# A change to a kernel

A Trainium2 kernel in raw Bass. Each change is traced through the code before it is run; then its result is given, and at the end why.

## The inputs

The reference program's inputs, by name, type and shape:

~~~text
L0_attn_x: float32 [8, 256, 128]
L0_attn_W_in: float32 [256, 128]
L0_attn_W_conv: float32 [128, 1, 4]
L0_attn_b_conv: float32 [128]
L0_attn_W_xproj: float32 [32, 128]
L0_attn_W_dt: float32 [128, 128]
L0_attn_b_dt: float32 [128]
L0_attn_A_log: float32 [128, 16]
L0_attn_ln_gamma: float32 [128]
L0_attn_ln_beta: float32 [128]
L0_attn_W_out: float32 [128, 128]
L0_attn_b_out: float32 [128]
L0_ffn_gate_w: float32 [8, 128]
L0_ffn_gate_up_w: float32 [8, 1024, 128]
L0_ffn_down_w: float32 [8, 128, 512]
~~~

## The kernel

This version passes the check below. Parts that the changes do not touch are left out, as marked.

~~~python
from contextlib import ExitStack
import concourse.bass as bass
from concourse import mybir
ALU = mybir.AluOpType
ACT = mybir.ActivationFunctionType
AX = mybir.AxisListType
F32 = mybir.dt.float32
F32R = mybir.dt.float32r
BF16 = mybir.dt.bfloat16
I32 = mybir.dt.int32
I16 = mybir.dt.int16
U32 = mybir.dt.uint32
P = 128
B, L, D = 8, 256, 128
T = B * L
C = T // P
GROUPS, GC = 4, C // 4
GT = GC * P
E, F, TOPK = 8, 512, 2
FC = F // P
J = TOPK * C
NT = (T * TOPK - E) // P + E
RING = 6
UNROLL = 6
HEAD, TAIL = 6, 3
LOOPS = (NT - TAIL - HEAD) // UNROLL
TURN_AHEAD, DOWN_AFTER = 2, 2
# ... lines 28 to 33 stand in the diff
WCOLS = GU + FC * D
N = 16
TAPS = 4
PAD = TAPS
BLEN = L + PAD
EPS = 1e-5
BC_PARTS = 3
BCR = BC_PARTS * 2 * N
IN_BANK, DECAY_BANK = 2, 4
Z_BANK = 4, 5, 6, 7
DT_BANK, BC_BANK = 6, 7
Y_AFTER = 2
PE_BC_AT, ACT_HI_AT, DVE_LO_AT, PE_DT_AT = 2, 5, 7, 5
ACT_ABS_AT, ACT_RELU_AT, ACT_EXP_AT, ACT_LN_AT = 8, 9, 9, 11
POOL_DELTA_AT, POOL_GATE_AT = 11, 12
ACT_BT_AT, PE_U_AT, ACT_U_AT = 10, 12, 15
Y_BANK = (0, 1, 0, 6)
ROUTER_BANK = 7
ROWS_FROM, ROWS_STEPS = 4, 8
TURN_BANK = 0
LOGITS_BANK = 2
CENTRED_BANK = 6
RAW_AT, HIT_AT, RANK_AT, OTHERS_AT = (7, 2 * C * E), (7, 3 * C * E), (6, 0), (6, C * E)
FAR = -3e38
START_BANK = 7
PIECES = (((0, 0, 2), (0, 2, 4), (1, 0, 4), (2, 0, 4), (3, 0, 4)),
# ... lines 60 to 63 left out
PREFIX_BANK = 1
# ... lines 65 to 76 left out
K_BLOCK = K_TILES + NT * JQ // 2
K_TILE = K_BLOCK + J // 2
K_P = K_TILE + NT
K_SEL = K_P + 1
K_ORDER = K_SEL + 2 * N
K_COLS = K_ORDER + E
# ... lines 83 to 88 left out
assert HEAD + LOOPS * UNROLL == NT - TAIL and UNROLL % RING == 0 and UNROLL % 6 == 0
# ... lines 90 to 99 left out
def tile_steps(engine, step):
    for i in range(HEAD):
        step(i, i % UNROLL, lambda k: (i + k) // RING)
    with engine.Fori(0, LOOPS) as m:
        for u in range(UNROLL):
            step(m * UNROLL + (HEAD + u), (HEAD + u) % UNROLL,
                 lambda k: m * (UNROLL // RING) + (HEAD + u + k) // RING)
    for i in range(NT - TAIL, NT):
        step(i, i % UNROLL, lambda k: (i + k) // RING)
# ... lines 109 to 118 left out
def macaron_block(nc, x_in, experts_in, consts_in, vectors_in, mats_in, out):
    with ExitStack() as ctx:
        def sb(name, shape, dt=F32):
            return ctx.enter_context(nc.sbuf_tensor(name, shape, dt))
        def sem(name):
            return ctx.enter_context(nc.semaphore(name))
        xn_dram = [nc.dram_tensor(f"xn_rows_{l}", (T, D), F32).ap() for l in range(2)]
        c_dram = nc.dram_tensor("c_rows", (GROUPS * N, GT), F32).ap()
        y_dram = [nc.dram_tensor(f"expert_rows_{l}", (TOPK * T, D), F32).ap() for l in range(2)]
        ps = ctx.enter_context(nc.psum_tensor("ps", [P, 8, 512], F32))
        consts = sb("consts", [P, K_COLS])
        vectors = sb("vectors", [P, V_COLS])
        mats = sb("mats", [P, M_COLS])
        ident = consts[:, K_IDENT:K_IDENT + P]
        tri_b = consts[:, K_TRI:K_IOTA].bitcast(BF16)
# ... lines 134 to 159 left out
        xn = sb("xn", [P, C, D])
        xnT = sb("xnT", [P, B, BLEN])
        stats = sb("stats", [P, C, 6])
        mv = sb("mv", [P, C, 2])
        var_e = sb("var_e", [P, C])
        rstd = sb("rstd", [P, C])
        yrstd = sb("yrstd", [P, C])
        var_y = sb("var_y", [P, C])
        shift = sb("shift", [P, C])
        neg_mean = sb("neg_mean", [P, C])
        shared = sb("shared", [P, 8 * GT])
        at_best = sb("at_best", [P, C, E])
        place = sb("place", [P, C, E])
        first = sb("first", [P, C])
        second_lg = sb("second_lg", [P, C, E])
        top = sb("top", [P, TOPK, C, E])
        picked = sb("picked", [P, C + 1, E], BF16)
        prod = sb("prod", [P, TOPK, C, E])
        best = sb("best", [P, TOPK, C])
        ldiff_raw = sb("ldiff_raw", [P, C])
        ldiff = sb("ldiff", [P, C])
        e2 = sb("e2", [P, C])
        den = sb("den", [P, C])
        half_w = sb("half_w", [P, TOPK, C])
        in_order = sb("in_order", [P, 3, C])
# ... lines 185 to 193 stand in the diff
        tile_end = sb("tile_end", [P, E])
        base = sb("base", [P, E])
        slot = sb("slot", [P, C, E])
        slot_of = sb("slot_of", [P, TOPK, C], I16)
        slot_i = sb("slot_i", [P, J], I16)
        slot_row = sb("slot_row", [P, J], I16)
        slot_tile = sb("slot_tile", [P, J], I16)
        JP = J // GROUPS
        PAIRS, PAIRS_G = J // JQ, JP // JQ
        iota_x = consts[:, K_IOTA:K_TILES].bitcast(BF16).rearrange("p (r j) -> p r j", j=JQ)
        tile_x = consts[:, K_TILES:K_BLOCK].bitcast(BF16).rearrange("p (t j) -> p t j", j=JQ)
        block_b = consts[:, K_BLOCK:K_TILE].bitcast(BF16)
        at_row, at_tile = 0, GROUPS * JP * P // 2
        at_ids = at_tile + J * NT // 2
        in_row = shared[:, at_row:at_tile].bitcast(BF16).rearrange("p (a r j) -> p a r j", a=PAIRS, j=JQ)
        in_tile = shared[:, at_tile:at_ids].bitcast(BF16).rearrange("p (a t j) -> p a t j", a=PAIRS, t=NT)
        ids_rhs = shared[:, at_ids:at_ids + J * NT].bitcast(BF16).rearrange(
            "p (v a t j) -> p v a t j", v=2, a=PAIRS, t=NT)
        put_f = sb("put_f", [P, NT])
        put_i = sb("put_i", [P, NT], I32)
        get_i = sb("get_i", [P, NT], I32)
        le_end = sb("le_end", [P, NT, E])
        exp_f = sb("exp_f", [P, NT])
        weights_i = sb("weights_i", [P, NT], I32)
        xg = sb("xg", [P, RING, D])
# ... lines 219 to 221 left out
        ysb = sb("ysb", [P, RING, D])
        ids = sb("ids", [P, NT])
        gate = sb("gate", [P, T])
# ... lines 225 to 234 left out
        bc = sb("bc", [BC_ROWS, T], F32R)
        c_sb = sb("c_sb", [BCR, T])
        bt = sb("bt", [P, 2, GC, N])
        ut = sb("ut", [P, 2, GC, D])
        scaled = sb("scaled", [P, 2, GC, D])
# ... lines 240 to 242 left out
        out_scaled = shared[:, 0:4 * GT].rearrange("p (q t) -> p q t", q=GROUPS)
        bx, hs = [rings[:, 0], rings[:, 1], gelu[:, 0], gelu[:, 1]], rings[:, 2:6]
        consts_in_s, vectors_in_s, mats_in_s = sem("consts_loaded"), sem("vectors_loaded"), sem("mats_loaded")
        consts_rest_s = sem("consts_rest_loaded")
        x_loaded = [sem(f"x_loaded_{g}") for g in range(GROUPS)]
        w_loaded, down_loaded = sem("w_loaded"), sem("down_loaded")
        dve_order, act_order, pool_order = sem("dve_order"), sem("act_order"), sem("pool_order")
        consts_ready = sem("consts_ready")
        setup_mm, setup_copied = sem("setup_mm"), sem("setup_copied")
        xnT_padded = sem("xnT_padded")
        var_ready, rstd_ready, shift_ready = sem("var_ready"), sem("rstd_ready"), sem("shift_ready")
        xn_ready = sem("xn_ready")
        xn_turned, xnT_ready = sem("xn_turned"), sem("xnT_ready")
        xn_stored = [sem(f"xn_stored_{g}") for g in range(GROUPS)]
        gate_centred, centred_copied = sem("gate_centred"), sem("centred_copied")
        logits_ready, ldiff_ready, e2_ready = sem("logits_ready"), sem("ldiff_ready"), sem("e2_ready")
        half_w_ready = sem("half_w_ready")
        picked_ready, prefix_ready = sem("picked_ready"), sem("prefix_ready")
        onehot_ready, onehot_used = sem("onehot_ready"), sem("onehot_used")
        in_tile_ready, rows_ready = sem("in_tile_ready"), sem("rows_ready")
        index_ready, experts_ready = sem("index_ready"), sem("experts_ready")
        gathered = [sem(f"gathered_{r}") for r in range(RING)]
        scattered = [sem(f"scattered_{r}") for r in range(RING)]
        x_turned, xT_ready = sem("x_turned"), sem("xT_ready")
        w_gate_ready, w_up_ready = sem("w_gate_ready"), sem("w_up_ready")
        gate_done, gelu_done = sem("gate_done"), sem("gelu_done")
# ... lines 269 to 275 stand in the diff
            sem("bc_made"), sem("dt_made"), sem("dt_read"), sem("exp_done"), sem("log_done"))
        bc_hi_done, bc_ready = sem("bc_hi_done"), sem("bc_ready")
        cb_added, decay_padded = sem("cb_added"), sem("decay_padded")
        delta_ready, dg_ready = sem("delta_ready"), sem("dg_ready")
        b_spread, decay_ready, sb_decay_ready = sem("b_spread"), sem("decay_ready"), sem("sb_decay_ready")
        sb_decay_padded = sem("sb_decay_padded")
        c_copied, c_stored, c_loaded = sem("c_copied"), sem("c_stored"), [sem(f"c_loaded_{r}") for r in range(C_RING)]
        bt_made, bt_copied, u_turned, u_copied = sem("bt_made"), sem("bt_copied"), sem("u_turned"), sem("u_copied")
        scaled_ready, scaled_turned = sem("scaled_ready"), sem("scaled_turned")
        bx_ready, h_ready, hc_ready, hc_summed = sem("bx_ready"), sem("h_ready"), sem("hc_ready"), sem("hc_summed")
        yT_ready, y_turned, out_done, out_added = sem("yT_ready"), sem("y_turned"), sem("out_done"), sem("out_added")
        router_mm, router_copied = sem("router_mm"), sem("router_copied")
        rows_made, out_rows_made = sem("rows_made"), sem("out_rows_made")
        out_scaled_s = sem("out_scaled")
        yvar_ready, yrstd_ready = sem("yvar_ready"), sem("yrstd_ready")
        stored = sem("stored")
        def spread(ap, axis, shape):
            return ap.unsqueeze(axis).to_broadcast(shape)
        def batch_pair(q):
            return xnT[:, 2 * q:2 * q + 2, PAD:BLEN]
        def y_bank(q):
            if isinstance(q, int):
                return ps[:, 7 - q % 2, :]
            return ps[:, bass.ds(q + 5, 1), :].rearrange("p o t -> p (o t)")
        def next_bank(q):
            if isinstance(q, int):
# ... lines 302 to 307 left out
        def grp(g):
            return slice(g * GC, (g + 1) * GC)
# ... lines 310 to 315 left out
        def _(sp):
            def store_c(q):
                sp.wait_ge(c_copied, q + 1)
                sp.dma_start(c_dram[q * N:(q + 1) * N], c_sb[BCR - N:BCR, group_cols(q)]).then_inc(c_stored, 16)
            def c_rows():
                store_c(0)
                for q in range(GROUPS):
                    sp.wait_ge(c_stored, 16 * (q + 1))
                    for n in range(N):
                        k = q * N + n
                        if n == C_STORE_AT and q + 1 < GROUPS:
                            store_c(q + 1)
                        if k == C_RING - 2:
                            sp.wait_ge(gate_ready, GROUPS)
                        if k >= C_RING:
                            sp.wait_ge(hc_ready, k - C_RING + 1)
                        sp.dma_start(c_row[k % C_RING], c_dram[k:k + 1].to_broadcast([P, GT])
                                     ).then_inc(c_loaded[k % C_RING], 16)
            sp.dma_start(consts[:, 0:K_FIRST], consts_in[:, 0:K_FIRST]).then_inc(consts_in_s, 16)
            for g in range(GROUPS):
                sp.dma_start(x[:, grp(g), :], x_in[:, grp(g), :]).then_inc(x_loaded[g], 16)
            sp.dma_start(consts[:, K_FIRST:K_COLS], consts_in[:, K_FIRST:K_COLS]).then_inc(consts_rest_s, 16)
            for e in range(E):
                sp.dma_start(w_gate_up[:, e, :], experts_in[:, e, 0:GU]).then_inc(w_loaded, 16)
            for l in range(2):
                rows = xn_dram[l].rearrange("(p c) d -> p c d", p=P)
                y_rows = y_dram[l].rearrange("(p k c) d -> p k c d", k=TOPK, p=P)
                for g in range(GROUPS):
                    wait_normalised(sp, 2 * l, g)
                    sp.dma_start(rows[:, grp(g), :], xn[:, grp(g), :]).then_inc(xn_stored[g], 16)
                if l == 0:
                    sp.dma_start(w_down[:], experts_in[:, :, GU:WCOLS]).then_inc(down_loaded, 16)
# ... lines 348 to 363 stand in the diff
                    c_rows()
# ... lines 365 to 370 stand in the diff
            order = [0]
            def chain(ins):
                order[0] += 1
                ins.then_inc(pool_order, 1)
                pool.wait_ge(pool_order, order[0])
            pool.memset(ones_b[:], 1.0)
            pool.memset(ones_f[:], 1.0)
            pool.memset(picked[:, C, :], 0.0)
            pool.memset(neg_one[:], -1.0)
            pool.memset(below[:], 0.0)
            pool.memset(eps[:], EPS)
            pool.memset(xnT[:, :, 0:PAD], 0.0).then_inc(xnT_padded, 1)
            pool.memset(sb_decay[:, :, 0:GT:L], 0.0).then_inc(sb_decay_padded, 1)
            chain(pool.memset(neg_half[:], -0.5))
            def rsqrt(s, g, groups=1):
                v = slice(g * GC, (g + groups) * GC)
                pool.wait_ge(var_ready, s * GROUPS + g + groups)
                pool.tensor_tensor(rstd[:, v], var_e[:, v], neg_half[:, v], ALU.pow).then_inc(rstd_ready, groups)
            def mean_shift(s, g, groups=1):
                v = slice(g * GC, (g + groups) * GC)
                pool.wait_ge(rstd_ready, s * GROUPS + g + groups)
                pool.tensor_tensor(shift[:, v], neg_mean[:, v], rstd[:, v], ALU.mult).then_inc(shift_ready, groups)
            def rsqrt_y(g):
                v = grp(g)
                pool.wait_ge(yvar_ready, g + 1)
                pool.tensor_tensor(yrstd[:, v], var_y[:, v], neg_half[:, v], ALU.pow).then_inc(yrstd_ready, 1)
            def add_output(q):
                pool.wait_ge(out_scaled_s, q + 1)
                pool.tensor_tensor(x[:, grp(q), :].rearrange("p c d -> p (c d)"),
                                   x[:, grp(q), :].rearrange("p c d -> p (c d)"), out_scaled[:, q],
                                   ALU.add).then_inc(out_added, 1)
            def ffn(l):
                t0 = l * NT
                def get(t):
                    r = t % RING
                    if t >= RING:
                        pool.wait_ge(x_turned, t0 + t - RING + 1)
                    pool.indirect_dma_start(
                        out=xg[:, r, :], out_offset=None, in_=xn_dram[l],
                        in_offset=bass.IndirectOffsetOnAxis(ap=get_i[:, t:t + 1].bitcast(U32), axis=0),
                        bounds_check=T - 1, oob_is_err=False).then_inc(gathered[r], 16)
                def put(t):
                    pool.wait_ge(y_ready, t0 + t + 1)
                    pool.indirect_dma_start(
                        out=y_dram[l], in_=ysb[:, t % RING, :], in_offset=None,
                        out_offset=bass.IndirectOffsetOnAxis(ap=put_i[:, t:t + 1].bitcast(U32), axis=0),
                        bounds_check=TOPK * T - 1, oob_is_err=False).then_inc(scattered[t % RING], 16)
# ... lines 418 to 420 left out
                for t in range(RING):
                    get(t)
                for t in range(RING, NT + PUT_AFTER):
# ... lines 424 to 427 left out
            def mamba():
# ... lines 429 to 434 left out
                pool.tensor_tensor(x[:], x[:], spread(out_c[:], 1, [P, C, D]), ALU.add).then_inc(cb_added, 1)
                pool.wait_ge(cb_added, 1)
                def add_delta(q):
                    pool.tensor_tensor(delta[:, group_cols(q)], delta[:, group_cols(q)], soft, ALU.add
# ... lines 439 to 480 left out
        def _(act):
# ... lines 482 to 486 left out
            def normalise(s, g):
                act.wait_ge(shift_ready, (GROUPS if s else 0) + g + 1)
                if s:
                    act.wait_ge(xn_stored[g], 16)
                for c in range(g * GC, (g + 1) * GC):
                    i = nc.scalar.activation(xn[:, c, :], x[:, c, :], ACT.Identity, bias=shift[:, c:c + 1],
                                             scale=rstd[:, c:c + 1])
                i.then_inc(xn_ready, 1)
            def scale_output(q):
                act.wait_ge(yrstd_ready, q + 1)
                act.wait_ge(out_done, q + 1)
                for c in range(GC):
                    i = nc.scalar.activation(out_scaled[:, q, c * P:(c + 1) * P], ps[:, 2 + q, c * P:(c + 1) * P],
                                             ACT.Copy, scale=yrstd[:, q * GC + c:q * GC + c + 1])
                i.then_inc(out_scaled_s, 1)
            def load_table(function, i):
                nc.scalar.activation(table_use[:, i:i + 1], consts[:, 0:1], function)
            def row_ids(l):
                act.wait_ge(in_tile_ready, l + 1)
                nc.scalar.activation(ids_rhs[:, 1], in_tile[:], ACT.Copy, scale=consts[:, K_P:K_P + 1]).then_inc(rows_ready, 1)
# ... lines 507 to 509 left out
            def ffn(l):
# ... lines 511 to 518 left out
                def gate_weights(t, slot):
                    at = act.snap(act_expert[slot % UNROLL], min_val=0, max_val=E - 1) * GU
# ... lines 521 to 547 left out
            def mamba():
# ... lines 549 to 558 left out
                def copy_bt(q, bank):
# ... lines 560 to 562 left out
                    nc.scalar.copy(bt[:, q % 2].rearrange("p c n -> p (c n)"), bank[:, 0:GC * N]).then_inc(bt_copied, 1)
# ... lines 564 to 607 left out
                def scale_u(q, n):
# ... lines 609 to 612 left out
                    for c in range(GC):
# ... lines 614 to 671 left out
            for g in range(GROUPS):
                normalise(0, g)
# ... lines 674 to 686 left out
            for g in range(GROUPS - 1):
                normalise(2, g)
            row_ids(1)
            normalise(2, GROUPS - 1)
# ... lines 691 to 693 left out
        def _(pe):
# ... lines 695 to 697 left out
            def turn_group(s, g):
# ... lines 699 to 705 left out
                for c in range(GC):
                    t = pe.transpose(ps[:, TURN_BANK + g % 2, c * P:(c + 1) * P], rows[:, g * GC + c, :], ident)
                t.then_inc(xn_turned, 1)
            flat_down = w_down[:].rearrange("p e w -> p (e w)")
            def centre_gate():
                pe.matmul(ps[:, CENTRED_BANK, 0:E], consts[:, K_CENTRE:K_CENTRE + P], consts[:, K_GATE:K_GATE + E],
                          start=True, stop=True).then_inc(gate_centred, 1)
            def logits(l, g):
                pe.wait_ge(xnT_ready, 2 * l * GROUPS + g + 1)
                for c in range(GC):
                    at = 2 * g + c // 2, PAD + (c % 2) * P
                    m = pe.matmul(ps[:, LOGITS_BANK, (g * GC + c) * E:(g * GC + c + 1) * E],
# ... lines 718 to 737 left out
            def setup():
# ... lines 739 to 742 left out
                pe.matmul(ps[:, SETUP_BANK[1], 0:P], consts[:, K_CENTRE:K_CENTRE + P], out_g[:],
# ... lines 744 to 746 left out
            def ffn(l):
                t0 = l * NT
                def turn_x(t, slot, n):
                    r = slot % RING
                    pe.wait_ge(gathered[r], (l * PER_SLOT[r] + n + 1) * 16)
# ... lines 752 to 783 left out
                def weights_at(slot, width):
                    return pe.snap(weights_reg[slot % UNROLL], min_val=0, max_val=E - 1) * width
# ... lines 786 to 807 left out
            def mamba():
# ... lines 809 to 847 left out
                def turned_b(q, bank):
                    for c in range(GC):
# ... lines 850 to 852 left out
                def turn_u(q):
                    pe.wait_ge(dg_ready, q + 1)
                    for c in range(GC):
# ... lines 856 to 874 left out
                def turn_scaled(q, n):
                    pe.wait_ge(scaled_ready, turned_before(q, n) + 1)
                    pe.wait_ge(h_ready, q * N + n - 3)
                    for c in range(GC):
# ... lines 879 to 939 left out
                def y_rows(q):
                    pe.wait_ge(yT_ready, q + 1)
                    for c in range(GC):
                        m = pe.transpose(ps[:, Y_BANK[q], c * P:(c + 1) * P], y_chunk(q, c), ident)
                    m.then_inc(y_turned, 1)
                def through_w_out(q):
                    for c in range(GC):
# ... lines 947 to 954 left out
                def through_out_gate(q):
                    for c in range(q * GC, (q + 1) * GC):
                        m = pe.matmul(ps[:, ROUTER_BANK, (C + c) * E:(C + c + 1) * E], y_chunk(q, c % GC), out_gate[:, 0:E],
# ... lines 958 to 1014 left out
        def _(dve):
            order = [0]
            def chain(ins):
                order[0] += 1
                ins.then_inc(dve_order, 1)
                dve.wait_ge(dve_order, order[0])
            def statistics(rows, g, ready_sem, var=var_e, negate=False):
                for c in range(GC):
                    i = dve.bn_stats(stats[:, g * GC + c, :], rows(c))
                chain(i)
                for c in range(GC):
                    i = dve.bn_aggr(mv[:, g * GC + c, :], stats[:, g * GC + c, :])
                chain(i)
                if negate:
                    dve.tensor_tensor(neg_mean[:, grp(g)], mv[:, grp(g), 0], neg_one[:, grp(g)], ALU.mult)
                dve.tensor_tensor(var[:, grp(g)], mv[:, grp(g), 1], eps[:, grp(g)], ALU.add).then_inc(ready_sem, 1)
            def input_statistics(g, negate=False):
                statistics(lambda c: x[:, g * GC + c, :], g, var_ready, negate=negate)
            def normalise(s, g):
                dve.wait_ge(rstd_ready, s * GROUPS + g + 1)
                if s:
                    dve.wait_ge(xn_stored[g], 16)
                for c in range(g * GC, (g + 1) * GC):
                    i = dve.tensor_scalar(xn[:, c, :], x[:, c, :], mv[:, c, 0:1], rstd[:, c:c + 1],
                                          ALU.subtract, ALU.mult)
                i.then_inc(xn_ready, 1)
            def route(l):
# ... lines 1042 to 1045 left out
                def take(rows, k):
                    chain(dve.tensor_reduce(best[:, k], rows, AX.X, ALU.max))
                    chain(dve.tensor_tensor(hit, rows, spread(best[:, k], 2, shape), ALU.is_equal))
                    chain(dve.tensor_tensor(rank, hit, spread(consts[:, K_ORDER:K_ORDER + E], 1, shape), ALU.mult))
                    chain(dve.tensor_reduce(first[:], rank, AX.X, ALU.min))
                    chain(dve.tensor_tensor(top[:, k], rank, spread(first[:], 2, shape), ALU.is_equal))
                dve.wait_ge(logits_ready, GROUPS)
                take(rows, 0)
                chain(dve.scalar_tensor_tensor(out=others, in0=top[:, 0], scalar=FAR, in1=rows,
                                               op0=ALU.mult, op1=ALU.add))
                take(others, 1)
                dve.tensor_tensor(picked[:, 0:C, :], top[:, 0], top[:, 1], ALU.add).then_inc(picked_ready, 1)
# ... lines 1058 to 1062 left out
                counts = ps[:, PREFIX_BANK, C * E:(C + 1) * E]
                with nc.allow_low_precision(reason="whole numbers up to 5000"):
                    chain(dve.tensor_scalar(ntile[:], counts, float(P - 1), None, ALU.add))
                chain(dve.tensor_scalar(ntile[:], ntile[:], -P, None, ALU.bitwise_and))
                chain(dve.tensor_tensor_scan(tile_end[:], ones_f[:], ntile[:], 0.0, ALU.mult, ALU.add))
                chain(dve.tensor_tensor(base[:], tile_end[:], ntile[:], ALU.subtract))
                chain(dve.tensor_tensor(slot[:], spread(base[:], 1, [P, C, E]),
                                        ps[:, PREFIX_BANK, 0:C * E].rearrange("p (c e) -> p c e", e=E), ALU.add))
                chain(dve.tensor_tensor(prod[:], top[:], spread(slot[:], 1, [P, TOPK, C, E]), ALU.mult))
                with nc.allow_low_precision(reason="one term of the sum is not 0, and it is a whole number"):
                    chain(dve.tensor_reduce(slot_of[:], prod[:], AX.X, ALU.add))
                dve.tensor_tensor(slot_i[:, 0:C], slot_of[:, 0], slot_of[:, 1], ALU.min)
                chain(dve.tensor_tensor(slot_i[:, C:J], slot_of[:, 0], slot_of[:, 1], ALU.max))
                dve.tensor_scalar(slot_row[:], slot_i[:], P - 1, None, ALU.bitwise_and)
                chain(dve.tensor_scalar(slot_tile[:], slot_i[:], -P, None, ALU.bitwise_and))
# ... lines 1078 to 1085 left out
                dve.tensor_tensor(ids_rhs[:, 0], in_tile[:], blocks(block_b, NT), ALU.mult)
                for g in range(GROUPS):
                    dve.tensor_tensor(in_row[:, g * PAIRS_G:(g + 1) * PAIRS_G], spread(iota_x, 1, [P, PAIRS_G, P, JQ]),
                                      blocks(slot_row[:, g * JP:(g + 1) * JP], P), ALU.is_equal).then_inc(onehot_ready, 1)
                dve.wait_ge(rstd_ready, (2 * l + 1) * GROUPS)
                dve.tensor_tensor(ldiff[:], ldiff_raw[:], rstd[:], ALU.mult).then_inc(ldiff_ready, 1)
                chain(dve.tensor_tensor(le_end[:], spread(consts[:, K_TILE:K_TILE + NT], 2, [P, NT, E]),
                                        spread(tile_end[:], 1, [P, NT, E]), ALU.is_ge))
                dve.wait_ge(onehot_used, (l + 1) * GROUPS)
                chain(dve.tensor_scalar(put_f[:], ps[:, 4, NT:2 * NT], float(J), float(J * P), ALU.mult, ALU.add))
                chain(dve.tensor_tensor(put_i[:], put_f[:], ps[:, 4, 0:NT], ALU.add))
                dve.tensor_scalar(get_p[:], put_i[:], 1, T - C, ALU.logical_shift_right, ALU.bitwise_and)
                chain(dve.tensor_scalar(get_c[:], put_i[:], C - 1, None, ALU.bitwise_and))
                dve.tensor_tensor(get_i[:], get_p[:], get_c[:], ALU.add).then_inc(index_ready, 1)
                chain(dve.tensor_reduce(exp_f[:], le_end[:], AX.X, ALU.add))
                dve.tensor_scalar(weights_i[:], exp_f[:], float(E - 1), None, ALU.min).then_inc(experts_ready, 1)
            def second_weights(l):
                dve.wait_ge(e2_ready, l + 1)
                for i, relation in enumerate((ALU.is_lt, ALU.is_gt, ALU.is_lt)):
                    dve.tensor_tensor(in_order[:, i], slot_of[:, 0], slot_of[:, 1], relation)
                chain(dve.tensor_scalar(den[:], e2[:], 1.0, None, ALU.add))
                chain(dve.reciprocal(den[:], den[:]))
                dve.tensor_scalar(half_w[:, 0], den[:], 0.5, None, ALU.mult)
                chain(dve.tensor_tensor(half_w[:, 1], den[:], e2[:], ALU.mult))
                chain(dve.tensor_scalar(half_w[:, 1], half_w[:, 1], 0.5, None, ALU.mult))
                dve.tensor_tensor(straight[:], in_order[:, 0:TOPK], half_w[:], ALU.mult)
# ... lines 1112 to 1124 stand in the diff
                dve.wait_ge(vectors_in_s, 16)
                for k in range(TAPS):
                    dve.tensor_scalar(conv_rows[:, k, :], mats[:, M_INX:M_INX + D], vectors[:, V_CONV + k:V_CONV + k + 1],
                                      None, ALU.mult)
                dve.tensor_scalar(out_g[:], mats[:, M_OUT:M_OUT + D], vectors[:, V_GAMMA:V_GAMMA + 1], None, ALU.mult)
                dve.tensor_copy(beta_b[:], vectors[:, V_BETA:V_BETA + 1].to_broadcast([P, P])).then_inc(consts_ready, 1)
            def output_constant():
                dve.wait_ge(setup_mm, 3)
                dve.tensor_tensor(out_c[:], ps[:, SETUP_BANK[2], 0:P], mats[:, M_BOUT:M_BOUT + D], ALU.add
                                  ).then_inc(setup_copied, 1)
            def ffn(l):
                t0 = l * NT
                def read_expert(t, slot):
                    dve.reg_load(dve_expert[slot % UNROLL], weights_i[0:1, bass.ds(t, 1)])
                def up_weights(t, slot):
                    at = dve.snap(dve_expert[slot % UNROLL], min_val=0, max_val=E - 1) * GU
                    if past(t0 + t - W_SLOTS + 1):
                        dve.wait_ge(up_done, t0 + t - W_SLOTS + 1)
                    dve.wait_ge(w_loaded, 16 * E)
                    dve.tensor_copy(w_now[:, slot % W_SLOTS, F:GU], flat_gate_up[:, bass.ds(at + F, F)]).then_inc(w_up_ready, 1)
                def h_act(t, slot):
                    dve.wait_ge(up_done, t0 + t + 1)
                    if past(t0 + t - H_SLOTS + 1):
                        dve.wait_ge(down_done, t0 + t - H_SLOTS + 1)
                    for i, half in enumerate(HALVES):
                        dve.wait_ge(gelu_done, 2 * (t0 + t) + i + 1)
                        dve.tensor_tensor(hact[:, slot % H_SLOTS, half], ps[:, UP_BANK[slot % 2], half],
                                          gelu[:, slot % 2, half], ALU.mult).then_inc(hact_done, 1)
                def y_copy(t, slot, n):
                    r = slot % RING
                    dve.wait_ge(down_done, t0 + t + 1)
                    if past(l * PER_SLOT[r] + n):
                        dve.wait_ge(scattered[r], (l * PER_SLOT[r] + n) * 16)
                    dve.tensor_copy(ysb[:, r, :], ps[:, RESULT_BANK[slot % 2], 0:D]).then_inc(y_ready, 1)
                def step(i, slot, rounds):
                    if within(i + TURN_AHEAD + 1):
                        read_expert(i + TURN_AHEAD + 1, slot + TURN_AHEAD + 1)
                    h_act(i, slot)
                    for lag in lags_of_step(i):
                        y_copy(i - lag, slot - lag, rounds(-lag))
                    if within(i + TURN_AHEAD):
                        up_weights(i + TURN_AHEAD, slot + TURN_AHEAD)
                    if l == 0 and isinstance(i, int) and i == NT - TAIL:
                        setup()
                dve.wait_ge(experts_ready, l + 1)
                for t in range(TURN_AHEAD + 1):
# ... lines 1171 to 1190 stand in the diff
                    m = dve.scalar_tensor_tensor(out=x[:, at, :], in0=hi_rows[g][:, c, :], scalar=row_w[:, 1, at:at + 1],
                                                 in1=x[:, at, :], op0=ALU.mult, op1=ALU.add)
                m.then_inc(x_moved, 1)
            def moved_statistics(i):
                dve.wait_ge(x_moved, i + 1)
                input_statistics(PIECES[0][i][0])
            def mamba():
                def gate_product(q):
                    dve.wait_ge(silu_done, q + 1)
                    dve.wait_ge(z_done, q + 1)
                    dve.tensor_tensor(gate[:, q * GT:(q + 1) * GT], ps[:, Z_BANK[q], :], silu[:, q % 2, :],
                                      ALU.mult).then_inc(gate_ready, 1)
                def bc_lo(q, bank):
# ... lines 1204 to 1219 stand in the diff
                dve.wait_ge(x_moved, len(PIECES[0]))
                gate_product(0)
                input_statistics(PIECES[0][4][0])
                normalise(1, 3)
                gate_product(1)
                bc_lo(0, ps[:, BC_BANK, :])
                dve.wait_ge(gate_ready, 2)
                for bank in range(2):
                    dve.memset(ps[:, DECAY_BANK + bank, 0:GT:L], 0.0).then_inc(decay_padded, 1)
                dve.wait_ge(log_done, 1)
                dve.tensor_tensor(delta[:, 0:GT], delta[:, 0:GT], soft, ALU.add).then_inc(delta_ready, 1)
                dve.wait_ge(delta_ready, 1)
                dve.tensor_tensor(gate[:, 0:GT], gate[:, 0:GT], delta[:, 0:GT], ALU.mult).then_inc(dg_ready, 1)
                def y_add(q, bank=None):
                    dve.wait_ge(hc_summed, (q + 1) * N)
                    at = xnT[:, bass.ds(q * 2, 2), PAD:BLEN]
                    dve.tensor_tensor(y_cols(q), (y_bank(q) if bank is None else bank).rearrange("p (b t) -> p b t", b=2), at,
                                      ALU.add).then_inc(yT_ready, 1)
                def b_times_input(q, n, bank=B_BANK):
                    if n not in PLAIN:
                        return
                    dve.wait_ge(b_spread, plain_before(q, n) + 1)
                    if n % 2 and bank == B_BANK:
                        to = row = ps[:, S_BANK + side(n), :]
                    else:
                        if bank == B_BANK and past(q * N + n - 3):
                            dve.wait_ge(h_ready, q * N + n - 3)
                        to, row = bx[1 if n == 1 else side(n)], ps[:, bank, :]
                    dve.tensor_tensor(to, row, gate[:, bass.ds(q * GT, GT)],
                                      ALU.mult).then_inc(bx_ready, 1)
                def scan(q, n, first):
                    k = q * N + n
                    if n in TURNED:
                        dve.wait_ge(scaled_turned, turned_before(q, n) + 1)
                    else:
                        dve.wait_ge(bx_ready, plain_before(q, n) + 1)
                    dve.wait_ge(sb_decay_ready if n % 2 else decay_ready, halves_before(q, n) + 1)
                    kept = sb_decay[:, side(n), :] if n % 2 else ps[:, DECAY_BANK + side(n), :]
                    added = ps[:, S_BANK + side(n), :] if n % 2 else bx[side(n)]
                    if first and n == 1:
                        added = bx[1]
                    if not first:
                        dve.wait_ge(hc_ready, k - 3)
                    dve.tensor_tensor_scan(hs[:, n % 4, :], kept, added, 0.0, ALU.mult, ALU.add).then_inc(h_ready, 1)
# ... lines 1264 to 1269 stand in the diff
                scan(0, 0, True)
                scan(0, 1, True)
                gate_product(2)
                gate_product(3)
                dve.wait_ge(h_ready, 2)
                b_times_input(0, 2)
                for n in range(2, N):
                    if n == N - 1:
                        scan(0, n, False)
                        dve.wait_ge(dg_ready, 2)
                    b_times_input((n + 1) // N, (n + 1) % N)
                    prepare(0, n)
                    if n < N - 1:
                        scan(0, n, n < 4)
                with dve.Fori(1, GROUPS - 1) as q:
                    for n in range(N):
                        if n == N - 1:
                            scan(q, n, False)
                            dve.wait_ge(dg_ready, q + 2)
                        b_times_input(q + (n + 1) // N, (n + 1) % N)
                        prepare(q, n)
                        if n < N - 1:
                            scan(q, n, False)
                        if n == Y_AFTER:
                            y_add(q - 1, next_bank(q))
# ... lines 1295 to 1306 left out
                y_statistics(2)
                y_statistics(3)
                dve.wait_ge(out_rows_made, GROUPS)
                dve.wait_ge(rows_made, ROWS_STEPS)
                dve.wait_ge(router_copied, 2)
                shape = [P, C, E]
                chain(dve.tensor_tensor(deviation[:], var_e[:], rstd[:], ALU.mult))
                chain(dve.tensor_tensor(row_part[:], ps[:, ROUTER_BANK, 0:C * E].rearrange("p (c e) -> p c e", e=E),
                                        spread(deviation[:], 2, shape), ALU.mult))
                chain(dve.tensor_tensor(row_part[:], row_part[:], spread(out_gate[:, E:2 * E], 1, shape), ALU.add))
                dve.wait_ge(yrstd_ready, GROUPS)
                chain(dve.tensor_tensor(out_part[:], ps[:, ROUTER_BANK, C * E:2 * C * E].rearrange("p (c e) -> p c e", e=E),
                                        spread(yrstd[:], 2, shape), ALU.mult))
                chain(dve.tensor_tensor(in_psum(*RAW_AT), row_part[:], out_part[:], ALU.add))
            def output_statistics(g):
                dve.wait_ge(out_added, g + 1)
                input_statistics(g, True)
            dve_expert = [dve.alloc_register(f"dve_expert_{r}") for r in range(UNROLL)]
            dve.wait_ge(xnT_padded, 1)
            for g in range(GROUPS):
                dve.wait_ge(x_loaded[g], 16)
                input_statistics(g, True)
            dve.wait_ge(consts_rest_s, 16)
            dve.wait_ge(xnT_padded, 1)
            route(0)
            ffn(0)
# ... lines 1333 to 1340 stand in the diff
    import numpy as np
    k = np.zeros((P, K_COLS), np.float32)
    i = np.arange(P)
    def halved(rows):
        bits = np.ascontiguousarray(np.broadcast_to(rows, (P, rows.shape[-1])), np.float32).view(np.uint32) >> 16
        return bits.astype(np.uint16).view(np.float32)
    k[:, K_TRI:K_IOTA] = halved((i[:, None] < i[None, :]).astype(np.float32))
    k[:, K_IOTA:K_TILES] = halved(np.repeat(np.arange(P), JQ))
    k[:, K_TILES:K_BLOCK] = halved(np.repeat(P * np.arange(NT), JQ))
    k[:, K_BLOCK:K_TILE] = halved(np.arange(J))
    k[:, K_CENTRE:K_CENTRE + P] = np.eye(P) - 1.0 / P
    k[:, K_IDENT:K_IDENT + P] = np.eye(P)
    k[:, K_TILE:K_TILE + NT] = P * np.arange(NT)
    k[:, K_P] = i - P
    k[:, K_ORDER:K_ORDER + E] = np.arange(E) - E
    k[:, K_GATE:K_GATE + E] = gate_w.T
    k[0:2 * 2 * N, K_SEL:K_SEL + 2 * N] = (i[0:2 * 2 * N, None] % (2 * N)) == np.arange(2 * N)
    return k
def kernel(**inputs):
    import numpy as np
    import concourse.bacc as bacc
    from concourse.bass_utils import run_bass_kernel_spmd
    a = {k.split("_", 2)[2]: np.asarray(v) for k, v in inputs.items()}
    col = lambda v: v.reshape(P, -1)
    gu = a["gate_up_w"].transpose(2, 0, 1)
    dn = a["down_w"].reshape(E, D, FC, P).transpose(3, 0, 2, 1).reshape(P, E, FC * D)
    arrays = {
        "x_rows": a["x"].reshape(C, P, D).transpose(1, 0, 2),
        "experts": np.concatenate([gu, dn], axis=2),
        "consts": _constants(a["gate_w"]),
        "vectors": np.concatenate([col(a["b_conv"]), col(a["b_dt"]), col(a["ln_gamma"]), col(a["ln_beta"]),
                                   a["W_conv"].reshape(D, TAPS), a["A_log"]], axis=1),
        "mats": np.concatenate([a["W_in"][:D], a["W_in"][D:].T, a["W_dt"].T, a["W_out"].T,
                                np.broadcast_to(a["b_out"], (P, D))] + [a["W_xproj"].T] * BC_PARTS, axis=1),
# ... lines 1375 to 1383 left out
~~~

## The check

Each version is built for the chip and then run in the instruction-level simulator with its race detector on. The run must end, and the outputs must be finite and agree with the reference within bounds. A version can fail by a data race, a semaphore race, a deadlock, NaN or inf, wrong values, a read of memory that it has not written, or a refusal by the build. The simulator fills memory that was never written with NaN and refuses most reads of bytes that still belong to an earlier tile.

## Change 1, to the kernel above

~~~diff
--- before.py
+++ after.py
@@ -28,6 +28,7 @@
 X_SLOTS, W_SLOTS, H_SLOTS = 3, 3, 3
 assert TURN_AHEAD == 2 and DOWN_AFTER == 2 and TURN_AHEAD < TAIL and DOWN_AFTER <= HEAD
 PUT_AFTER = RING + TURN_AHEAD + DOWN_AFTER
+LEAST_TILES = T * TOPK // P
 PER_SLOT = tuple(len(range(r, NT, RING)) for r in range(RING))
 HALVES = slice(0, F // 2), slice(F // 2, F)
 GU = 2 * F
@@ -185,9 +186,9 @@
         straight = sb("straight", [P, TOPK, C])
         crossed = sb("crossed", [P, TOPK, C])
         row_w = sb("row_w", [P, TOPK, C])
-        below = sb("below", [P, RING * max(PER_SLOT)])
-        lo_tiles = sb("lo_tiles", [P, RING])
-        lo_count = sb("lo_count", [P, RING], I32)
+        below = sb("below", [P, TOPK, RING * max(PER_SLOT)])
+        tiles_in = sb("tiles_in", [P, TOPK, RING])
+        row_count = sb("row_count", [P, TOPK, RING], I32)
         get_p = sb("get_p", [P, NT], I32)
         get_c = sb("get_c", [P, NT], I32)
         ntile = sb("ntile", [P, E], I16)
@@ -269,7 +270,8 @@
         up_done, hact_done = sem("up_done"), sem("hact_done")
         down_done, y_ready = sem("down_done"), sem("y_ready")
         y_loaded = [[sem(f"y_loaded_{l}_{i}") for i in range(len(PIECES[l]))] for l in range(2)]
-        lo_known, lo_landed, lo_loaded, lo_added = sem("lo_known"), sem("lo_landed"), sem("lo_loaded"), sem("lo_added")
+        rows_known, lo_loaded, lo_added = sem("rows_known"), sem("lo_loaded"), sem("lo_added")
+        rows_landed = sem("rows_landed")
         x_moved = sem("x_moved")
         conv_done, z_done, silu_done, gate_ready = sem("conv_done"), sem("z_done"), sem("silu_done"), sem("gate_ready")
         bc_made, dt_made, dt_read, exp_done, log_done = (
@@ -348,16 +350,18 @@
                     sp.wait_ge(gathered[RING - 1], 16)
                     sp.dma_start(mats[:], mats_in).then_inc(mats_in_s, 16)
                     sp.dma_start(vectors[:], vectors_in).then_inc(vectors_in_s, 16)
-                sp.wait_ge(lo_known, l + 1)
-                counts = [sp.value_load(lo_count[0:1, r:r + 1], min_val=16 * (l * PER_SLOT[r] + 1),
-                                        max_val=16 * (l + 1) * PER_SLOT[r]) for r in range(RING)]
-                for r in range(RING):
-                    sp.wait_ge(scattered[r], counts[r])
-                sp.sem_inc(lo_landed, 1)
-                sp.wait_ge(lo_landed, l + 1)
+                sp.wait_ge(rows_known, l + 1)
+                def rows_of(k):
+                    least = [len(range(r, LEAST_TILES, RING)) if k else 1 for r in range(RING)]
+                    counts = [sp.value_load(row_count[0:1, k, r:r + 1], min_val=16 * (l * PER_SLOT[r] + least[r]),
+                                            max_val=16 * (l + 1) * PER_SLOT[r]) for r in range(RING)]
+                    for r in range(RING):
+                        sp.wait_ge(scattered[r], counts[r])
+                    sp.sem_inc(rows_landed, 1)
+                    sp.wait_ge(rows_landed, TOPK * l + k + 1)
+                rows_of(0)
                 sp.dma_start(lo_rows, y_rows[:, 0]).then_inc(lo_loaded, 16)
-                for r in range(RING):
-                    sp.wait_ge(scattered[r], 16 * (l + 1) * PER_SLOT[r])
+                rows_of(1)
                 for i, (g, a, b) in enumerate(PIECES[l]):
                     sp.dma_start(hi_rows[g][:, a:b], y_rows[:, 1, g * GC + a:g * GC + b]).then_inc(y_loaded[l][i], 16)
                 if l == 0:
@@ -365,6 +369,8 @@
             for i, (g, a, b) in enumerate(PIECES[1]):
                 sp.wait_ge(x_moved, len(PIECES[0]) + i + 1)
                 sp.dma_start(out[:, g * GC + a:g * GC + b, :], x[:, g * GC + a:g * GC + b, :]).then_inc(stored, 16)
+            for r in range(RING):
+                sp.wait_ge(scattered[r], 16 * 2 * PER_SLOT[r])
             sp.wait_ge(stored, 16 * len(PIECES[1]))
         @block.gpsimd
         def _(pool):
@@ -1112,13 +1118,15 @@
                 chain(dve.tensor_tensor(crossed[:], in_order[:, 1:1 + TOPK], half_w[:], ALU.mult))
                 dve.tensor_tensor(row_w[:, 0], straight[:, 0], straight[:, 1], ALU.add)
                 dve.tensor_tensor(row_w[:, 1], crossed[:, 0], crossed[:, 1], ALU.add).then_inc(half_w_ready, 1)
-            def count_lo_tiles(l):
-                chain(dve.tensor_scalar(below[:, 0:NT], consts[:, K_TILE:K_TILE + NT], base[:, E - 1:E], None, ALU.is_lt))
-                chain(dve.tensor_reduce(lo_tiles[:], below[:].rearrange("p (m r) -> p r m", r=RING), AX.X, ALU.add))
+            def count_tiles(l):
+                for k, end in enumerate((base, tile_end)):
+                    i = dve.tensor_scalar(below[:, k, 0:NT], consts[:, K_TILE:K_TILE + NT], end[:, E - 1:E], None, ALU.is_lt)
+                chain(i)
+                chain(dve.tensor_reduce(tiles_in[:], below[:].rearrange("p k (m r) -> p k r m", r=RING), AX.X, ALU.add))
                 for r in range(RING):
-                    i = dve.tensor_scalar(lo_count[:, r:r + 1], lo_tiles[:, r:r + 1], 16.0, 16.0 * l * PER_SLOT[r],
+                    i = dve.tensor_scalar(row_count[:, :, r], tiles_in[:, :, r], 16.0, 16.0 * l * PER_SLOT[r],
                                           ALU.mult, ALU.add)
-                i.then_inc(lo_known, 1)
+                i.then_inc(rows_known, 1)
             def setup():
                 dve.tensor_copy(sel_r[:], consts[:, K_SEL:K_SEL + 2 * N])
                 dve.wait_ge(mats_in_s, 16)
@@ -1171,20 +1179,21 @@
                     read_expert(t, t)
                 for t in range(TURN_AHEAD):
                     up_weights(t, t)
-                count_lo_tiles(l)
+                count_tiles(l)
                 second_weights(l)
                 tile_steps(dve, step)
                 y_copy(NT - 1, (NT - 1) % UNROLL, (NT - 1) // RING)
-            def add_lo(l):
+            def add_lo(l, i):
+                g, a, b = PIECES[l][i]
                 dve.wait_ge(half_w_ready, l + 1)
                 dve.wait_ge(lo_loaded, 16 * (l + 1))
-                for c in range(C):
+                for c in range(g * GC + a, g * GC + b):
                     m = dve.scalar_tensor_tensor(out=x[:, c, :], in0=lo_rows[:, c, :], scalar=row_w[:, 0, c:c + 1],
                                                  in1=x[:, c, :], op0=ALU.mult, op1=ALU.add)
                 m.then_inc(lo_added, 1)
             def add_hi(l, i):
                 g, a, b = PIECES[l][i]
-                dve.wait_ge(lo_added, l + 1)
+                dve.wait_ge(lo_added, l * len(PIECES[0]) + i + 1)
                 dve.wait_ge(y_loaded[l][i], 16)
                 for c in range(a, b):
                     at = g * GC + c
@@ -1204,16 +1213,20 @@
                     dve.wait_ge(bc_hi_done, q + 1)
                     part = bc[0:2 * N, group_cols(q)]
                     dve.tensor_tensor(part, bank[0:2 * N], part.bitcast(F32), ALU.subtract).then_inc(bc_ready, 1)
-                add_lo(0)
-                output_constant()
+                add_lo(0, 0)
+                add_lo(0, 1)
                 add_hi(0, 0)
                 add_hi(0, 1)
+                output_constant()
                 moved_statistics(1)
+                add_lo(0, 2)
+                normalise(1, 0)
                 add_hi(0, 2)
-                normalise(1, 0)
+                add_lo(0, 3)
                 moved_statistics(2)
                 add_hi(0, 3)
                 normalise(1, 1)
+                add_lo(0, 4)
                 moved_statistics(3)
                 add_hi(0, 4)
                 normalise(1, 2)
@@ -1264,6 +1277,8 @@
                 def prepare(q, n):
                     if n == DVE_LO_AT:
                         bc_lo(q + 1, next_bank(q))
+                for r in range(RING):
+                    dve.wait_ge(scattered[r], 16 * PER_SLOT[r])
                 dve.wait_ge(dg_ready, 1)
                 b_times_input(0, 0)
                 b_times_input(0, 1, PREP_BANK)
@@ -1333,8 +1348,10 @@
             mamba()
             route(1)
             ffn(1)
-            add_lo(1)
+            add_lo(1, 0)
             for i in range(len(PIECES[1])):
+                if i + 1 < len(PIECES[1]):
+                    add_lo(1, i + 1)
                 add_hi(1, i)
 _INS = ["x_rows", "experts", "consts", "vectors", "mats"]
 def _constants(gate_w):
~~~

### Trace

**1. Hunks in order.**
- Constant `LEAST_TILES` = 4096 // 128 = 32.
- `below` becomes [P, 2, 42]. `tiles_in` and `row_count` become [P, 2, 6], one half per row kind.
- Semaphores: `rows_known` and `rows_landed` replace `lo_known` and `lo_landed`.
- SP: `rows_of(0)` precedes the low-row load and `rows_of(1)` precedes the high-row loads. The full wait on `scattered` is gone there and stands at the kernel's end.
- DVE: `count_tiles` counts against both `base` and `tile_end`.
- DVE: `add_lo(l, i)` works by piece, so `lo_added` rises once per piece.
- DVE in `mamba`: new interleaving, `output_constant` later, and a full wait on `scattered` before `dg_ready`.
- Final loop: low pieces run one ahead of high pieces.

**2. Sizes.** NT = 4088 // 128 + 8 = 31 + 8 = 39. PER_SLOT is (7, 7, 7, 6, 6, 6), so `RING * max(PER_SLOT)` = 42. The growth is 42 + 6 + 6 words per partition, which is small. The loop splits 39 as 6 + 30 + 3.

**3. Is `below` fully written before the reduce?** The tensor_scalars write columns 0:39 for k = 0 and 1. Columns 39:42 of both halves come from `pool.memset(below[:], 0.0)`, which covers the new shape. Pool increments `xnT_padded` on a later memset, and DVE waits on it before its first work. No byte is left as NaN.

**4. Are the new operands legal?** The rearranged input is [P, 2, 6, 7] with steps 42, 1, 6: partition plus three dims, like `prod[:]` in the same kind of reduce. Output `tiles_in[:]` is [P, 2, 6] in F32, so no low-precision case arises. `row_count[:, :, r]` and `tiles_in[:, :, r]` are both [P, 2] with step 6. The pointer scalars `base[:, 7:8]` and `tile_end[:, 7:8]` are F32 and begin at partition 0 like the other operands. `chain(i)` follows the second compare. The Trainium skill describes the Vector queue as strict FIFO, and the wait on the last instruction stands between the writes and the reduce, which is the form `statistics` uses. The reduce is chained before the six conversions, and the last of these carries `rows_known`.

**5. Do the counts have the right meaning?** `slot_i` places the smaller slot in the low half. A token's two experts differ, so its smaller slot belongs to an expert below 7 and lies under `base[7]`. Every larger slot lies under `tile_end[7]`. Tile t holds a row only if 128·t < `tile_end[7]`. With a total of 36 tiles, slots 0 to 5 each count 6, and tiles 36, 37, 38 are excluded. Their `put_i` stays J·P = 4096, above `bounds_check=TOPK * T - 1` = 4095, so they write no row. The high load needs nothing from them.

**6. Can a count leave the `value_load` bounds?** At least 4096 rows need 32 tiles. For r = 0 and 1, `range(r, 32, 6)` has 6 members; for the other slots it has 5. The maximum of 39 tiles gives PER_SLOT. For l = 1, r = 0 the range is 16·13 to 16·14. For k = 0, 2048 low rows fill at least 16 tiles, so each slot has at least one. The bounds hold for both layers.

**7. Can a wait on `scattered[r]` be filled by two DMAs in flight?** The Trainium skill (DMA page) warns that a shared semaphore can reach 16·n from the partial increments of two transfers. Here `y_copy` for round n waits `scattered[r] >= (l * PER_SLOT[r] + n) * 16` before writing `ysb`. `put` then waits `y_ready`. So the put of tile t + 6 follows completion of tile t, and each multiple of 16 belongs to finished transfers.

**8. `rows_landed`.** SP increments and waits at 1 and 2 for l = 0, then 3 and 4 for l = 1: `TOPK * l + k + 1`. It is the only incrementer shown. The sequence agrees.

**9. Which reads of the trailing scatters lose their order?** Tiles past `tile_end` still read `ysb` and `put_i`. Route(1) rewrites `put_i`. The new DVE loop waits for 16·PER_SLOT = 112 or 96 on each slot inside `mamba`, ahead of `route(1)`. Pool issues all its puts in `ffn(0)` before its `mamba`, and the DVE copies that feed them precede this point, so no cycle forms. `ysb` reuse in layer 1 waits in `y_copy`. At the end, SP waits 16·2·PER_SLOT, so nothing stays outstanding.

**10. Does the earlier high load hit a buffer in use?** `hi_rows[g]` is now written while up to seven padding tiles may still be in PE, ACT and DVE. If it shared bytes with `gelu`, `hact` or `w_now`, this would race. The definitions of `hi_rows`, `lo_rows`, `rings` and `c_row` are left out. No printed line shows such sharing, so this stays a risk and not a finding. The same holds for `c_row` against `ysb`: SP reaches `c_rows` without the full wait.

**11. WAR on `row_count`.** SP loads both halves for l = 0 before issuing the high loads. DVE waits every `y_loaded[0][i]` in `add_hi`, well before `count_tiles(1)`. That orders the rewrite.

**12. Piece order, layer 0.** `add_lo(0,0)` and `add_lo(0,1)` bring `lo_added` to 2; `add_hi` waits for 1 and 2. `moved_statistics(1)` waits `x_moved` 2 and reads group 0, columns 0:4, covered by pieces 0 and 1. `add_lo(0,2)` then gives 3, and `add_hi(0,2)` waits for 3. `add_lo(0,3)` gives 4 before `add_hi(0,3)`, and `add_lo(0,4)` gives 5 before `add_hi(0,4)`. Each high add names the same 2 or 4 columns as its low add. All 16 columns are covered once.

**13. Does any early stage read an unfinished `x`?** `normalise(1, 0)` reads group 0 only, after both its pieces, and needs `rstd_ready` 5, which follows group 0's variance. `normalise(1, 1)` follows piece 2 and its statistics. Low rows of groups 2 and 3 are now read after `normalise(1, 0)` writes `xn` group 0. Even a same-index overlay of `lo_rows` on `xn` would be consumed by group first; the actual place is unseen.

**14. `output_constant` later.** It waits `setup_mm` 3, produced by PE from DVE's earlier `setup()`. The `add_hi` calls moved ahead wait only on DMAs and DVE's own counts, so no cycle appears. Pool's read of `out_c` has its waits in omitted lines; the producer's increment is unchanged.

**15. Layer 1.** `add_lo(1,0)` makes `lo_added` 6, `add_lo(1,1)` makes 7, and `add_hi(1,0)` waits for 6. The last trip adds no low piece, and its wait equals 5 + len(PIECES[1]), already reached. SP stores piece i after `x_moved`, while DVE's low adds touch later pieces. The list for layer 1 is omitted, but it already had to cover `x` for `add_hi` and the stores.

**16. Weighing.** No printed line yields a fault. The riskiest new access is the high-row load issued before the padding scatters end. On the DRAM side, the `tile_end` count through `rows_of(1)` closes it; on the SBUF side it rests on unseen layouts. The `put_i` reuse is closed by the DVE wait on `scattered`. The forecast is a pass, with a data race on an aliased `hi_rows` or `c_row` as the main alternative.

Verdict before the run: it passes the check (chance of passing: 73 in 100).

### Result

The version passed the check.

## Why change 1 passed

A near version failed with a data race:

~~~text
RaceCondition: Single-core race (core 0)
WRITE(put_i) without proper synchronization with prior op READ(put_i) that updates scattered_5 to 96, but this WRITE only waited on scattered_5 >= 80.
Prior Instruction I-819 :  PL DMACopy out=[dt.float32@expert_rows_0_set:[[128, 4096], [1, 128]]] in=[dt.float32@ysb_set+640:[[768, 128], [1, 128]], dt.uint32@put_i_set+35:[[39, 128], [1, 1]], R[Pool_val_4095_817]] queue=qPoolDynamic mode=Copy oob_is_err=False cce_op=AluOpType.bypass single_packet=False ant_dge_precooked=False  update:S[scattered_5]+=16
[cut]
~~~

From that version to this one:

~~~diff
--- before.py
+++ after.py
@@ -353,7 +353,6 @@
                 sp.wait_ge(rows_known, l + 1)
                 def rows_of(k):
-                    least = 1 if k == 0 else LEAST_TILES
-                    counts = [sp.value_load(row_count[0:1, k, r:r + 1],
-                                            min_val=16 * (l * PER_SLOT[r] + len(range(r, least * RING if k == 0 else least, RING))),
+                    least = [len(range(r, LEAST_TILES, RING)) if k else 1 for r in range(RING)]
+                    counts = [sp.value_load(row_count[0:1, k, r:r + 1], min_val=16 * (l * PER_SLOT[r] + least[r]),
                                             max_val=16 * (l + 1) * PER_SLOT[r]) for r in range(RING)]
                     for r in range(RING):
@@ -1279,4 +1278,6 @@
                     if n == DVE_LO_AT:
                         bc_lo(q + 1, next_bank(q))
+                for r in range(RING):
+                    dve.wait_ge(scattered[r], 16 * PER_SLOT[r])
                 dve.wait_ge(dg_ready, 1)
                 b_times_input(0, 0)
~~~

The place most easily broken is the reuse of `put_i`. In layer 0 all 39 tiles are scattered, but `rows_of(1)` waits only for those that start below `tile_end`, and at least 32 do. The high rows can therefore load, and DVE can go on into `mamba`, while a padding tile's scatter still reads its column of `put_i`.

The message shows exactly this. I-819 reads `put_i_set+35`, tile 35, slot 5, and brings `scattered_5` to 16·6 = 96. The later write of `put_i` had waited only for 80, five transfers. That writer is likely `chain(dve.tensor_tensor(put_i[:], put_f[:], ...))` in `route(1)`; the message, as cut here, does not show the writing instruction.

The deciding difference is `dve.wait_ge(scattered[r], 16 * PER_SLOT[r])`. It stands in DVE's `mamba`, before `route(1)`, and waits for 112 on slots 0 to 2 and 96 on slots 3 to 5. The other hunk restates the `value_load` bounds and orders nothing.

The original kernel had no such DVE wait. There SP waited for `16 * (l + 1) * PER_SLOT[r]` before the high loads, and DVE's waits on `y_loaded` carried that order. The rule, from the message, is that the rewrite must be ordered after the reading DMA's own increment. The skill's DMA page agrees that only the full count shows completion. The chip was not run.

The trace in hindsight. The forecast was right. Step 9 decided it: it named the trailing scatters' reads of `put_i`, the rewrite in `route(1)` and the new DVE wait of 112 or 96. Step 16 ranked the early high-row load above this reuse; the near run shows a race on `put_i`. Step 10 rested on left-out layouts of `hi_rows`, `lo_rows` and `c_row`; the pass reports no race there in the simulator and settles nothing about the chip. Step 9's claim that Pool issues every put before its `mamba` also leaned on left-out lines of `ffn`; the ended run agrees with it. Step 8's sole incrementer was checked in printed lines only.

To carry over. When a full DMA wait is narrowed to the transfers whose data is needed, list every buffer that the remaining transfers still read, offset tables included, and find the wait for their full count before each rewrite.
